# A change to a kernel

A Trainium2 kernel in raw Bass. Each change is traced through the code before it is run; then its result is given, and at the end why.

## The inputs

From the reference program:

~~~python
kernel_name = 'mk_decoder_postln_d2_seqx_r4_038e91'
~~~

The reference program's inputs, by name, type and shape:

~~~text
x: float32 [32, 256, 256]
ctx_1024: float32 [32, 77, 256]
mask_BxS2_ik0: int32 [32, 77]
L0_attn_Wq: float32 [256, 256]
L0_attn_bq: float32 [256]
L0_attn_Wk: float32 [256, 256]
L0_attn_bk: float32 [256]
L0_attn_Wv: float32 [256, 256]
L0_attn_bv: float32 [256]
L0_attn_Wo: float32 [256, 256]
L0_attn_bo: float32 [256]
L0_xattn_w_q: float32 [256, 256]
L0_xattn_w_kv: float32 [256, 512]
L0_xattn_w_proj: float32 [256, 256]
L0_xattn_b_proj: float32 [256]
L0_xattn_g_x: float32 [256]
L0_xattn_b_x: float32 [256]
L0_xattn_g_kv: float32 [256]
L0_xattn_b_kv: float32 [256]
L0_ffn_attn_mask: bool [1024, 1024]
L0_ffn_Wg: float32 [256, 16]
L0_ffn_Wq: float32 [16, 256, 64]
L0_ffn_bq: float32 [16, 64]
L0_ffn_Wkv: float32 [16, 256, 128]
L0_ffn_bkv: float32 [16, 128]
L0_ffn_Wo: float32 [16, 64, 256]
L0_ffn_bo: float32 [256]
L0_ffn_ln_g: float32 [256]
L0_ffn_ln_b: float32 [256]
L1_attn_g: float32 [256]
L1_attn_W_in: float32 [1024, 256]
L1_attn_W_out: float32 [256, 512]
L1_attn_conv_w: float32 [512, 4]
L1_attn_conv_b: float32 [512]
L1_attn_W_x: float32 [33, 512]
L1_attn_W_dt: float32 [512, 1]
L1_attn_b_dt: float32 [512]
L1_attn_A_log: float32 [512, 16]
L1_attn_D: float32 [512]
L1_xattn_Wq: float32 [256, 256]
L1_xattn_bq: float32 [256]
L1_xattn_Wk: float32 [256, 256]
L1_xattn_bk: float32 [256]
L1_xattn_Wv: float32 [256, 256]
L1_xattn_bv: float32 [256]
L1_xattn_Wo: float32 [256, 256]
L1_xattn_bo: float32 [256]
L1_ffn_w_gate: float32 [1024, 256]
L1_ffn_w_up: float32 [1024, 256]
L1_ffn_w_down: float32 [256, 1024]
~~~

## The kernel

This version passes the check below. Parts that the changes do not touch are left out, as marked.

~~~python
import concourse.bass as bass
from concourse import mybir
from contextlib import ExitStack
fp32 = mybir.dt.float32
bf16 = mybir.dt.bfloat16
i32 = mybir.dt.int32
ALU = mybir.AluOpType
ACT = mybir.ActivationFunctionType
AX = mybir.AxisListType
P = 128
B = 32
S = 256
D = 256
T = S // P
# ... lines 15 to 91 left out
        self.I = I = wd_d.shape[0]
# ... lines 93 to 105 left out
def linear_attention(nc, x_in, x_out, wqT, bq, wkvT, bkv, woT, bo, ident_d, blocks_d):
# ... lines 107 to 112 left out
    with Stage(nc, "la") as st:
# ... lines 114 to 151 left out
        xT_made, xT_copied = sem("xT_made"), sem("xT_copied")
# ... lines 153 to 169 left out
        def _(sp):
# ... lines 171 to 176 left out
            for p in range(2):
                sp.sem_inc(y_stored[p], 16)
# ... lines 179 to 190 left out
        def _(pe):
            def turn(j, b):
# ... lines 193 to 197 left out
                last.then_inc(xT_made, 1)
# ... lines 199 to 263 left out
        def _(act):
            def turned(j, b):
                act.wait_ge(xT_made, number(j, b) + 1)
                act.activation(xT[:, b % 2], pX[:, :, :], ACT.Copy).then_inc(xT_copied, 1)
            def attended(j, b):
                act.wait_ge(oT_made, number(j, b) + 1)
                act.activation(oT[:, b % 2], pO[:, :, :], ACT.Copy).then_inc(oT_copied, 1)
            def batch(this, nxt, before):
                n, p = number(*this) + 1, this[1] % 2
                act.wait_ge(q_made, n)
                for f in range(C):
                    last = act.activation(eq[:, p, f, :], pQ[:, f, :], ACT.Exp, bias=bq_c[:, f:f + 1])
# ... lines 276 to 287 left out
        def _(pool):
            def add_bias(j, b):
                pool.wait_ge(xT_made, number(j, b) + 1)
# ... lines 291 to 363 left out
def cross_attention(nc, name, x_in, x_out, ctx_d, wq_d, wkv_d, wo_d, bo_d, ident_d, heads_d,
# ... lines 365 to 373 left out
    with Stage(nc, name) as st:
# ... lines 375 to 444 left out
        xT_made, xT_copied, cT_made, cT_copied = sem("xT_made"), sem("xT_copied"), sem("cT_made"), sem("cT_copied")
# ... lines 446 to 477 left out
        def _(sp):
# ... lines 479 to 510 left out
            for p in range(2):
                sp.sem_inc(y_stored[p], 16)
# ... lines 513 to 527 left out
        def _(pe):
            def turn_x(j, b, before):
# ... lines 530 to 542 left out
                last.then_inc(xT_made, 1)
# ... lines 544 to 667 left out
        def _(act):
            def copy_x(j, b):
                act.wait_ge(xT_made, number(j, b) + 1)
                for c in range(C):
                    last = act.activation(xT[:, b % 2, c, :], pG[1][:, c * S:(c + 1) * S], ACT.Identity,
                                          **(dict(bias=norms[:, 1, c:c + 1], scale=norms[:, 0, c:c + 1]) if normed else {}))
                last.then_inc(xT_copied, 1)
            def copy_ctx(j, b):
                act.wait_ge(cT_made, number(j, b) + 1)
                for c in range(C):
                    last = act.activation(cT[:, b % 2, c, :], pG[1][:, c * CTX:(c + 1) * CTX], ACT.Identity,
                                          **(dict(bias=norms[:, 3, c:c + 1], scale=norms[:, 2, c:c + 1]) if normed else {}))
                last.then_inc(cT_copied, 1)
            def copy_q(j, b):
                act.wait_ge(q_made, number(j, b) + 1)
                for f in range(C):
                    last = act.activation(qT[:, b % 2, f, :], pG[0][:, f * S:(f + 1) * S], ACT.Identity, scale=0.25,
                                          **(dict(bias=bq4[:, f:f + 1]) if bq_d is not None else {}))
                last.then_inc(q_copied, 1)
            def copy_k(j, b):
                act.wait_ge(kv_made, number(j, b) + 1)
                for f in range(C):
                    last = act.activation(kT[:, b % 2, f, :], pG[1][:, f * CTX:(f + 1) * CTX], ACT.Identity,
                                          **(dict(bias=bqk[:, 1, f:f + 1]) if bk_d is not None else {}))
                last.then_inc(k_copied, 1)
            def copy_v(j, b):
# ... lines 694 to 696 left out
                last = act.activation(v[:, b % 2, :], pG[1][0:CTX, D:2 * D], ACT.Copy)
# ... lines 698 to 704 left out
            def turned(j, b, u):
                for h in range(2):
                    act.wait_ge(eT_made, 2 * unit_number(j, b, u) + (h + 1))
                    act.activation(eT[:, u // T, halves[h][0]:halves[h][-1] + 1, u % T, :], pE[h][:, 0:len(halves[h]), :],
                                   ACT.Copy).then_inc(eT_copied, 1)
            def copy_o(j, b, c):
                act.wait_ge(oT_made, 2 * number(j, b) + (c + 1))
                act.activation(oT[:, b % 2, c, :], pG[1][:, 0:S], ACT.Copy).then_inc(oT_ready, 1)
# ... lines 713 to 744 left out
            def norm_apply(j, b):
                p = b % 2
                act.wait_ge(n_rstd_ready, number(j, b) + 1)
                for t in range(T):
                    act.activation(xn[:, p, t, :], x[:, b, t, :], ACT.Identity, bias=n_shift[:, p, t:t + 1], scale=n_rstd[:, p, t:t + 1])
                act.activation(cn[:, p, :], cx[:, b, :], ACT.Identity, bias=n_shift[0:CTX, p, T:T + 1],
                               scale=n_rstd[0:CTX, p, T:T + 1]).then_inc(n_ready, 1)
            def finish(j, b):
# ... lines 753 to 755 left out
                for t in range(T):
                    last = act.activation(y[:, p, t, :], r[:, p, t, :], ACT.Identity, bias=shift[:, p, t:t + 1], scale=rstd[:, p, t:t + 1])
                last.then_inc(y_ready, 1)
            act.sem_inc(eT_copied, 2)
# ... lines 760 to 762 left out
            if bq_d is not None:
                act.wait_ge(bv_turned, 1)
                act.activation(bvT[:, :, :].rearrange("p c q -> p (c q)"), pG[0][:, 0:D], ACT.Copy).then_inc(bv_copied, 1)
                act.activation(bq4[:, :], bqk[:, 0, :], ACT.Copy, scale=0.25).then_inc(bq4_ready, 1)
# ... lines 767 to 783 left out
        def _(pool):
# ... lines 785 to 808 left out
            def add_bias(j, b):
                pool.wait_ge(n_ready if normed else xT_made, number(j, b) + 1)
# ... lines 811 to 849 left out
        def _(dve):
# ... lines 851 to 894 left out
            def residual(j, b):
# ... lines 896 to 901 left out
                dve.sem_inc(res_added, 1)
# ... lines 903 to 924 left out
            dve.sem_inc(setup_done, 1)
# ... lines 926 to 940 left out
def cross_attention_in_halves(nc, name, x_in, x_out, ctx_d, wq_d, wkv_d, wo_d, bo_d, ident_d, heads_d,
# ... lines 942 to 951 left out
    with Stage(nc, name) as st:
# ... lines 953 to 1022 left out
        xT_made, xT_copied, cT_made, cT_copied = sem("xT_made"), sem("xT_copied"), sem("cT_made"), sem("cT_copied")
# ... lines 1024 to 1056 left out
        def _(sp):
# ... lines 1058 to 1089 left out
            for p in range(2):
                sp.sem_inc(y_stored[p], 16)
# ... lines 1092 to 1108 left out
        def _(pe):
            def turn_x(j, b, before):
# ... lines 1111 to 1123 left out
                last.then_inc(xT_made, 1)
# ... lines 1125 to 1249 left out
        def _(act):
            def copy_x(j, b):
                act.wait_ge(xT_made, number(j, b) + 1)
                for c in range(C):
                    last = act.activation(xT[:, b % 2, c, :], pG[1][:, c * S:(c + 1) * S], ACT.Identity,
                                          **(dict(bias=norms[:, 1, c:c + 1], scale=norms[:, 0, c:c + 1]) if normed else {}))
                last.then_inc(xT_copied, 1)
            def copy_ctx(j, b):
                act.wait_ge(cT_made, number(j, b) + 1)
                for c in range(C):
                    last = act.activation(cT[:, b % 2, c, :], pG[1][:, c * CTX:(c + 1) * CTX], ACT.Identity,
                                          **(dict(bias=norms[:, 3, c:c + 1], scale=norms[:, 2, c:c + 1]) if normed else {}))
                last.then_inc(cT_copied, 1)
            def copy_q(j, b):
                act.wait_ge(q_made, number(j, b) + 1)
                for f in range(C):
                    last = act.activation(qT[:, b % 2, f, :], pG[0][:, f * S:(f + 1) * S], ACT.Identity, scale=0.25,
                                          **(dict(bias=bq4[:, f:f + 1]) if bq_d is not None else {}))
                last.then_inc(q_copied, 1)
            def copy_k(j, b):
                act.wait_ge(kv_made, number(j, b) + 1)
                for f in range(C):
                    last = act.activation(kT[:, b % 2, f, :], pG[1][:, f * CTX:(f + 1) * CTX], ACT.Identity,
                                          **(dict(bias=bqk[:, 1, f:f + 1]) if bk_d is not None else {}))
                last.then_inc(k_copied, 1)
            def copy_v(j, b):
# ... lines 1276 to 1278 left out
                last = act.activation(v[:, b % 2, :], pG[1][0:CTX, D:2 * D], ACT.Copy)
# ... lines 1280 to 1286 left out
            def turned(j, b, u):
                for h in range(2):
                    act.wait_ge(eT_made, 2 * unit_number(j, b, u) + (h + 1))
                    act.activation(eT[:, u // T, halves[h][0]:halves[h][-1] + 1, u % T, :], pE[h][:, 0:len(halves[h]), :],
                                   ACT.Copy).then_inc(eT_copied, 1)
            def copy_o(j, b, c):
                act.wait_ge(oT_made, 2 * number(j, b) + (c + 1))
                act.activation(oT[:, b % 2, c, :], pG[1][:, 0:S], ACT.Copy).then_inc(oT_ready, 1)
# ... lines 1295 to 1326 left out
            def norm_apply(j, b):
                p = b % 2
                act.wait_ge(n_rstd_ready, number(j, b) + 1)
                for t in range(T):
                    act.activation(xn[:, p, t, :], x[:, b, t, :], ACT.Identity, bias=n_shift[:, p, t:t + 1], scale=n_rstd[:, p, t:t + 1])
                act.activation(cn[:, p, :], cx[:, b, :], ACT.Identity, bias=n_shift[0:CTX, p, T:T + 1],
                               scale=n_rstd[0:CTX, p, T:T + 1]).then_inc(n_ready, 1)
            def finish(j, b):
# ... lines 1335 to 1337 left out
                for t in range(T):
                    last = act.activation(y[:, p, t, :], r[:, p, t, :], ACT.Identity, bias=shift[:, p, t:t + 1], scale=rstd[:, p, t:t + 1])
                last.then_inc(y_ready, 1)
            act.sem_inc(eT_copied, 2)
# ... lines 1342 to 1346 left out
            if bq_d is not None:
                act.activation(bq4[:, :], bqk[:, 0, :], ACT.Copy, scale=0.25).then_inc(bq4_ready, 1)
# ... lines 1349 to 1354 left out
            if bv_d is not None:
                act.wait_ge(bv_turned, 1)
                act.activation(bvT[:, :, :].rearrange("p c q -> p (c q)"), pG[0][:, 0:D], ACT.Copy).then_inc(bv_copied, 1)
# ... lines 1358 to 1366 left out
        def _(pool):
# ... lines 1368 to 1391 left out
            def add_bias(j, b):
                pool.wait_ge(n_ready if normed else xT_made, number(j, b) + 1)
# ... lines 1394 to 1432 left out
        def _(dve):
# ... lines 1434 to 1483 left out
            def residual(j, b):
# ... lines 1485 to 1490 left out
                dve.sem_inc(res_added, 1)
# ... lines 1492 to 1513 left out
            dve.sem_inc(setup_done, 1)
# ... lines 1515 to 1531 left out
def expert_attention(nc, x_in, x_out, wg_d, wq_d, wkv_d, wo_d, bqkv_d, bo_d, ln_d, ident_d, iota_d, posmask_d,
# ... lines 1533 to 1544 left out
    with Stage(nc, "ea") as outer:
# ... lines 1546 to 1577 left out
        with Stage(nc, "route") as st:
# ... lines 1579 to 1683 left out
            def _(act):
                for u in range(NU + GATHER):
                    if u < NU:
                        act.wait_ge(hT_made, u + 1)
                        act.activation(hT[:, u % 2], ph[u % 2][:, :, :, :], ACT.Copy).then_inc(hT_copied, 1)
# ... lines 1689 to 1692 left out
                    if u >= GATHER:
                        v = u - GATHER
                        act.wait_ge(slots_made, v + 1)
                        act.activation(hg[:, :, 2 * SP * v:2 * SP * (v + 1)],
                                       pg[v % 2][:, :, :, :, :].rearrange("p c k t s -> p (c k) (t s)"),
                                       ACT.Copy).then_inc(slots_copied, 1)
# ... lines 1699 to 1740 left out
        with Stage(nc, "expert") as st:
# ... lines 1742 to 1824 left out
            def _(act):
                def keys(e):
                    act.wait_ge(k_made, e + 1)
                    act.activation(k_sb[:, e % 2], pk[:, :, :], ACT.Identity, bias=bkq[:, e, 0:1]).then_inc(k_ready, 1)
                def values(e):
                    act.wait_ge(v_made, e + 1)
                    at_least(act, av_ready, e - 1)
                    act.activation(v_sb[:, e % 2], pw[:, :, :], ACT.Identity, bias=bv[:, e, 0:1]).then_inc(v_ready, 1)
                def expo(e):
                    act.wait_ge(max_ready, e + 1)
                    act.activation(prob[:, e % 2, :], pa[0:4, :], ACT.Exp, bias=nmax[:, e % 2:e % 2 + 1],
                                   accum_out=rsum[:, e % 2:e % 2 + 1]).then_inc(exp_done, 1)
                def output(e):
                    act.wait_ge(out_made, e + 1)
                    for c in range(C):
                        last = act.activation(of_expert(c, e), po[:, :, c, :], ACT.Identity, bias=bo[:, c:c + 1])
# ... lines 1841 to 1891 left out
        with Stage(nc, "scatter") as st:
# ... lines 1893 to 1954 left out
            def _(act):
                def stage(k):
                    act.activation(slots[:, k % 2].rearrange("p t k s -> p k t s"),
                                   hg[:, :, 2 * SP * k:2 * SP * (k + 1)].rearrange("p k (t s) -> p k t s", t=2),
                                   ACT.Copy).then_inc(slots_ready, 1)
                def copy(k):
                    act.wait_ge(turn_made, k + 1)
                    for t in range(2):
                        last = act.activation(turned[:, k % 2, t], pt[2 * (k % 2) + t][:, :, :], ACT.Copy)
                    last.then_inc(turn_copied, 1)
                def normalise(out, src, n, which, ready):
                    for t in range(2):
                        at = 2 * which + t
                        last = act.activation(out[:, t, :], src[:, t, :], ACT.Identity, bias=shift[:, n % 2, at:at + 1],
                                              scale=rstd[:, n % 2, at:at + 1])
# ... lines 1970 to 2047 left out
def mamba(nc, x_in, x_out, ct_dram, g_d, win_d, wout_d, conv_d, wx_d, dtp_d, alog_d, ident_d):
# ... lines 2049 to 2053 left out
    TT = GB * T
# ... lines 2055 to 2059 left out
    with Stage(nc, "ma") as st:
# ... lines 2061 to 2078 left out
        xr = sb("xr", [P, TT, D])
# ... lines 2080 to 2107 left out
        py = ps("py", [P, TT, DI])
# ... lines 2109 to 2115 left out
        xT_made, xT_copied, in_made, conv_done = sem("xT_made"), sem("xT_copied"), sem("in_made"), sem("conv_done")
# ... lines 2117 to 2154 left out
        def _(sp):
            def load_x(g):
                sp.dma_start(x[:, :, :], xf_in[g]).then_inc(x_loaded, 16)
            def load_xr(g):
                sp.dma_start(xr[:, :, :], xf_in[g]).then_inc(xr_loaded, 16)
# ... lines 2160 to 2169 left out
            def group(g, par, first, last):
                for s in range(N):
                    if s == 1 and not last and not (type(g) is int and g + 2 >= NG):
                        sp.wait_ge(xT_made, 2 * g + 4)
# ... lines 2174 to 2194 left out
            sp.sem_inc(y_stored, 32)
            sp.sem_inc(ct_stored, 16)
            sp.wait_ge(xT_made, 2)
# ... lines 2198 to 2206 left out
        def _(pe):
            def turn_x(n, c):
# ... lines 2209 to 2215 left out
                last.then_inc(xT_made, 1)
# ... lines 2217 to 2294 left out
            def project_out(g, t, piece):
# ... lines 2296 to 2301 left out
                if piece == 0:
                    pe.matmul(out, twice[:, :], xr[:, t, :], start=True, stop=False)
# ... lines 2304 to 2379 left out
        def _(act):
            link = Chain(act, act_chain, 0)
            def copy_z(n, par, t, src=pm[1]):
# ... lines 2383 to 2385 left out
                act.activation(sz[:, par, t, :], src[:, :], ACT.Copy).then_inc(z_copied, 1)
# ... lines 2387 to 2390 left out
            def copy_xT(n, c):
                act.wait_ge(xT_made, 2 * n + (c + 1))
                act.activation(xnT[:, c, :], pm[c][:, :], ACT.Copy, scale=gain[:, c:c + 1]).then_inc(xT_copied, 1)
            def first_tap(n, par, f, src=pm[0]):
                act.wait_ge(in_made, IC * n + (f + 1))
                act.activation(xc[:, par, f, :], src[:, :], ACT.Identity, bias=conv[:, f, 4:5], scale=conv[:, f, 3:4]).then_inc(tap_ready, 1)
# ... lines 2397 to 2402 left out
            def copy_parameters(n):
                act.wait_ge(ct_made, n + 1)
                act.wait_ge(ct_stored, 16 * n + 16)
                act.activation(ct[0:2 * N + 1, :], pm[0][0:2 * N + 1, :], ACT.Copy).then_inc(ct_copied, 1)
            def copy_b(n, par):
                act.wait_ge(b_made, n + 1)
                act.activation(b_t[:, par], pm[0][:, :].rearrange("p (t k) -> p t k", t=TT)[:, :, 1:N + 1], ACT.Copy).then_inc(b_copied, 1)
            def step_size(n, par, half):
# ... lines 2411 to 2414 left out
                for c in (2 * half, 2 * half + 1):
                    act.activation(dt[:, par, c, :], pm[0][:, :], ACT.Relu, bias=dtp[:, 1, c:c + 1], scale=dtp[:, 0, c:c + 1])
                    last = act.activation(av[:, c, :], pm[0][:, :], ACT.Abs, bias=dtp[:, 1, c:c + 1], scale=dtp[:, 0, c:c + 1])
                last.then_inc(l_used, 1)
            def step_exp(n, half):
                act.wait_ge(l_used, 2 * n + (half + 1))
                act.activation(av[:, 2 * half:2 * half + 2, :], av[:, 2 * half:2 * half + 2, :], ACT.Exp, scale=-1.0).then_inc(w_ready, 1)
# ... lines 2422 to 2424 left out
            def copy_uT(n, par, c):
                act.wait_ge(uT_made, IC * n + (c + 1))
                act.activation(uT[:, par, :, c * P:(c + 1) * P], pm[0][:, :].rearrange("p (t d) -> p t d", t=TT),
                               ACT.Copy).then_inc(uT_copied, 1)
            def copy_gated(g, t):
                act.wait_ge(yv_made, TT * g + (t + 1))
                act.activation(yv[:, :, t * P:(t + 1) * P], pm[1][:, :].rearrange("p (c t) -> p c t", c=IC),
                               ACT.Copy).then_inc(yv_copied, 1)
            def scale_b(g, par, s):
# ... lines 2434 to 2437 left out
                for t in range(TT - DVE_TILES.get(s, 0) - POOL_TILES.get(s, 0)):
                    last = act.activation(bu[:, s % 2, t, :], uT[:, par, t, :], ACT.Copy, scale=b_t[:, par, t, s:s + 1])
                last.then_inc(bu_ready, 1)
            def decay(g, par, s):
                for c in range(IC):
# ... lines 2443 to 2445 left out
                    act.activation(a[:, s % 2, c, :].rearrange("p (b t) -> p b t", b=GB)[:, :, 1:S],
                                   dt[:, par, c, :].rearrange("p (b t) -> p b t", b=GB)[:, :, 1:S],
                                   ACT.Exp, scale=A[:, c, s:s + 1]).then_inc(a_ready, 1)
# ... lines 2449 to 2505 left out
            link(act.activation(A[:, :, :], A[:, :, :], ACT.Copy, scale=-1.0))
# ... lines 2507 to 2534 left out
        def _(pool):
# ... lines 2536 to 2540 left out
            def rms_diagonal(n):
                link.wait()
                if not (type(n) is int and n == 0):
                    pool.wait_ge(xT_made, 2 * n)
# ... lines 2545 to 2589 left out
            pool.sem_inc(multiplied, 2 * IC)
            pool.sem_inc(summed, 2 * IC)
# ... lines 2592 to 2601 left out
        def _(dve):
# ... lines 2603 to 2714 left out
            dve.sem_inc(setup_done, 1)
            dve.sem_inc(bu_turned, 2 * IC)
            dve.sem_inc(scanned, 8)
            dve.sem_inc(gated, TT)
# ... lines 2719 to 2738 left out
def bit_ffn(nc, x_in, x_out, weights_ahead):
    ident, wgu_f, wd_f, wsum, I = (weights_ahead.ident, weights_ahead.wgu_f, weights_ahead.wd_f, weights_ahead.wsum,
                                   weights_ahead.I)
    IC = I // P
    ROUND = 12582912.0
    FLOOR = 1e-5
    NT = 2 * B
    XB = 8
    BT = 2 * XB
    with Stage(nc, "ff") as st:
# ... lines 2749 to 2759 left out
        x = sb("x", [P, XB, T, D])
        xtop = sb("xtop", [P, 4, T])
        xunit = sb("xunit", [P, 4, T])
        xscale = sb("xscale", [P, 4, T])
        fgu = sb("fgu", [P, 4, T, 2])
        xr = sb("xr", [P, T, D])
# ... lines 2766 to 2784 left out
        x_loaded = [sem(f"x_loaded{b}") for b in range(XB)]
        y_stored = [sem(f"y_stored{p}") for p in range(2)]
        xs_ready, fgu_ready, xr_ready, w_clipped = sem("xs_ready"), sem("fgu_ready"), sem("xr_ready"), sem("w_clipped")
        xT_made, xT_copied = sem("xT_made"), sem("xT_copied")
# ... lines 2789 to 2807 left out
        def batch_count(tile):
            j, k = tile
            return XB * j + (k // 2 + 1)
# ... lines 2811 to 2814 left out
        def _(sp):
            for b in range(XB):
                sp.dma_start(x[:, b], batch_tiles(x_in, b)).then_inc(x_loaded[b], 16)
            for p in range(2):
                sp.sem_inc(y_stored[p], 16)
            def store(j, b):
                sp.wait_ge(y_ready, BT * j + 2 * (b + 1))
                sp.dma_start(batch_tiles(x_out, XB * j + b), y[:, b % 2]).then_inc(y_stored[b % 2], 16)
            with sp.Fori(0, TURNS - 1) as j:
                for b in range(XB):
                    store(j, b)
                    sp.dma_start(x[:, b], batch_tiles(x_in, XB * j + (b + XB))).then_inc(x_loaded[b], 16)
            for b in range(XB):
                store(TURNS - 1, b)
            for p in range(2):
                sp.wait_ge(y_stored[p], 16 * (B // 2 + 1))
        @block.tensor
        def _(pe):
            def is_first(tile):
                return type(tile[0]) is int and tile == (0, 0)
            def project(tile, m, out, done):
                k = tile[1]
                if is_first(tile):
                    pe.wait_ge(w_ready, m + 1)
                for half in range(2):
                    for c in range(C):
                        last = pe.matmul(out[:, half * 512:(half + 1) * 512], xT[:, k // 2 % 2, k % 2, c, :],
                                         wgu[:, m, c, half * 512:(half + 1) * 512], start=(c == 0), stop=(c == C - 1))
                last.then_inc(done, 1)
            def down(tile):
                k = tile[1]
                pe.wait_ge(hT_copied, count(tile))
                pe.wait_ge(d_scaled, count(tile))
                if is_first(tile):
                    pe.wait_ge(w_ready, 3)
                for c in range(IC):
                    last = pe.matmul(pd[:, 0:D], hT[:, k % 2, c, :], wd[:, c, :], start=(c == 0), stop=(c == IC - 1))
                last.then_inc(down_made, 1)
            def turn_x(tile):
                pe.wait_ge(xr_ready, batch_count(tile))
                for t in range(T):
                    for c in range(C):
                        last = pe.transpose(px[:, t, c, :], xr[:, t, c * P:(c + 1) * P], ident[:, :])
                last.then_inc(xT_made, 1)
            def turn_h(tile):
                k = tile[1]
                pe.wait_ge(hr_ready, count(tile))
                for c in range(IC):
                    last = pe.transpose(ph[:, c, :], hr[:, k % 2, c * P:(c + 1) * P], ident[:, :])
                last.then_inc(hT_made, 1)
            def slot(odd, n_2, n_1, n, n1, n2, n3, n4):
                if n1 is not None:
                    if not odd or n1[1] % 2 == 0:
                        pe.wait_ge(xT_copied, batch_count(n1))
                    pe.wait_ge(g_ready, count(n1))
                    project(n1, 0, pgate, gate_made)
                if n_2 is not None:
                    down(n_2)
                if n1 is not None:
                    pe.wait_ge(h_ready, count(n1))
                    project(n1, 1, pup, up_made)
                if not odd and n2 is not None:
                    turn_x(n2)
                if n_1 is not None:
                    turn_h(n_1)
            pe.wait_ge(ones_ready, 1)
            pe.matmul(pd[:, 0:3], ones[:, :], wsum[:, :], start=True, stop=True).then_inc(wtotal_made, 1)
            lead(slot, -4, -3, -2)
            lead(slot, -1)
            tiles(pe, slot)
        @block.scalar
        def _(act):
            def gate(tile):
                k = tile[1]
                if k % 2 == 0:
                    act.wait_ge(fgu_ready, batch_count(tile))
                act.wait_ge(gate_made, count(tile))
                act.activation(g[:, k % 2], pgate[:, :], ACT.Silu, scale=fgu[:, k // 2 % 4, k % 2, 0:1]).then_inc(g_ready, 1)
            def scale_down(tile):
                k = tile[1]
                act.wait_ge(down_made, count(tile))
                act.wait_ge(fd_ready, count(tile))
                act.wait_ge(r_ready, count(tile))
                act.activation(scaled[:, k % 2], pd[:, 0:D], ACT.Copy, scale=fd[:, k % 4:k % 4 + 1]).then_inc(d_scaled, 1)
            def scale_h(tile):
                k = tile[1]
# ... lines 2901 to 2928 stand in the diff
                    copy_x(n2)
                if n_1 is not None:
                    copy_h(n_1)
            def weight(m):
                w, q = weights[m]
                act.wait_ge(w_clipped, m + 1)
                act.activation(q, w, ACT.Copy, bias=-ROUND).then_inc(w_ready, 1)
            act.activation(warm[:, :], wsum[:, 0:1], ACT.Silu)
            act.sem_inc(g_ready, 1)
            act.sem_inc(d_scaled, 1)
            weight(0)
            lead(slot, -4, -3, -2)
            weight(1)
            lead(slot, -1)
            weight(2)
            tiles(act, slot)
        @block.gpsimd
        def _(pool):
            def factors_x(tile):
                m = tile[1] // 2
                pool.wait_ge(xs_ready, batch_count(tile))
                pool.tensor_tensor(fgu[:, m % 4], xunit[:, m % 4, :].unsqueeze(2).broadcast_to([P, T, 2]),
                                   wmean[:, 0:2].unsqueeze(1).broadcast_to([P, T, 2]), ALU.mult).then_inc(fgu_ready, 1)
            def factor_d(tile):
                k = tile[1] % 4
                pool.wait_ge(hs_ready, count(tile))
                pool.tensor_tensor(fd[:, k:k + 1], hunit[:, k:k + 1], wmean[:, 2:3], ALU.mult).then_inc(fd_ready, 1)
            def residual(tile):
                k = tile[1]
                pool.wait_ge(d_scaled, count(tile) + 1)
                pool.tensor_tensor(r[:, k % 4, :], scaled[:, k % 2], x[:, k // 2, k % 2, :], ALU.add).then_inc(r_ready, 1)
            def finish(tile):
                j, k = tile
                q, b = k % 4, k // 2
                pool.wait_ge(var_ready, count(tile))
                if k % 2 == 0:
                    pool.wait_ge(y_stored[b % 2], 16 * (XB // 2) * j + 16 * (b // 2 + 1))
                link(pool.tensor_tensor(veps[:, q:q + 1], mv[:, q, 1:2], eps[:, :], ALU.add))
                link(pool.tensor_tensor(rstd[:, q:q + 1], veps[:, q:q + 1], minus_half[:, :], ALU.pow))
                pool.tensor_tensor(pool_spacer[:, :], eps[:, :], eps[:, :], ALU.add)
                pool.tensor_scalar(y[:, b % 2, k % 2, :], r[:, q, :], mv[:, q, 0:1], rstd[:, q:q + 1],
                                   ALU.subtract, ALU.mult).then_inc(y_ready, 1)
            def slot(odd, n_2, n_1, n, n1, n2, n3, n4):
                if n_2 is not None:
                    residual(n_2)
                if n is not None:
                    factor_d(n)
                if n_2 is not None:
                    finish(n_2)
                if not odd and n4 is not None:
                    factors_x(n4)
            link = Chain(pool, pool_chain, 2 * BT)
            pool.memset(eps[:, :], LN_EPS)
            link(pool.memset(minus_half[:, :], -0.5))
            pool.sem_inc(r_ready, 2)
            pool.wait_ge(wmean_ready, 1)
            lead(slot, -4, -3, -2, -1)
            tiles(pool, slot, link)
        @block.vector
        def _(dve):
            def unit_and_scale(unit, scale, top):
                link(dve.tensor_scalar(unit, top, FLOOR, 1.0 / 127.0, ALU.max, ALU.mult))
                return dve.reciprocal(scale, unit)
            def top_x(tile):
                j, k = tile
                m = k // 2
# ... lines 2995 to 3000 stand in the diff
                dve.wait_ge(g_ready, count(tile) + 1)
                dve.wait_ge(up_made, count(tile))
                link(dve.scalar_tensor_tensor(out=h[:, k % 2], in0=pup[:, :], scalar=fgu[:, k // 2 % 4, k % 2, 1:2], in1=g[:, k % 2],
                                              op0=ALU.mult, op1=ALU.mult))
                dve.sem_inc(h_ready, 1)
                link(dve.tensor_reduce(htop[:, q:q + 1], h[:, k % 2], AX.X, ALU.max, apply_absolute_value=True))
                unit_and_scale(hunit[:, q:q + 1], hscale[:, q:q + 1], htop[:, q:q + 1]).then_inc(hs_ready, 1)
            def moments(tile):
                q = tile[1] % 4
                dve.wait_ge(r_ready, count(tile) + 2)
                link(dve.bn_stats(stats[:, q, :], r[:, q, :]))
                dve.memset(spacer[:, :], 0.0)
                dve.bn_aggr(mv[:, q, :], stats[:, q, :]).then_inc(var_ready, 1)
# ... lines 3014 to 3019 stand in the diff
                    top_x(n4)
            link = Chain(dve, chain, 5 * BT)
            def weight(m):
                w, _ = weights[m]
                link(dve.tensor_scalar(w, w, wscale[:, m:m + 1], ROUND, ALU.mult, ALU.add))
                dve.tensor_scalar(w, w, ROUND - 1.0, ROUND + 1.0, ALU.max, ALU.min).then_inc(w_clipped, 1)
            dve.memset(ones[:, :], 1.0).then_inc(ones_ready, 1)
            dve.wait_ge(wtotal_made, 1)
            link(dve.tensor_scalar(wmean[:, :], pd[:, 0:3], 1.0 / (I * D), FLOOR, ALU.mult, ALU.max))
# ... lines 3029 to 3034 stand in the diff
            lead(slot, -2, -1)
            weight(2)
            tiles(dve, slot, link)
STAGES = 6
def decoder(nc, a, out):
    scratch = [nc.dram_tensor(f"act{n}", [B, S, D], fp32, kind="Internal").ap() for n in range(6)]
    acts = [a["x"], *scratch][:STAGES] + [out]
    linear_attention(nc, acts[0], acts[1], a["L0_attn_WqT"], a["L0_attn_bq"], a["L0_attn_WkvT"], a["L0_attn_bkv"],
                     a["L0_attn_WoT"], a["L0_attn_bo"], a["ident"], a["head_blocks"])
    if STAGES > 1:
        cross_attention(nc, "xa0", acts[1], acts[2], a["ctx"], a["L0_xattn_wq"], a["L0_xattn_wkv"], a["L0_xattn_wproj"],
                        a["L0_xattn_bproj"], a["ident"], a["head_columns"], mask_d=a["mask"],
                        norms_d=[a["L0_xattn_" + n] for n in ("g_x", "b_x", "g_kv", "b_kv")])
    if STAGES > 2:
        expert_attention(nc, acts[2], acts[3], a["L0_ffn_Wg"], a["L0_ffn_Wq"], a["L0_ffn_Wkv"], a["L0_ffn_Wo"], a["L0_ffn_bqkv"],
                         a["L0_ffn_bo"], a["L0_ffn_ln"], a["ident"], a["batch_iota"], a["position_mask"], a["sum4"], a["pick4"])
    if STAGES > 3:
        ct_dram = nc.dram_tensor("ma_ct_dram", [2, 33, 2 * S], fp32, kind="Internal").ap()
        mamba(nc, acts[3], acts[4], ct_dram, a["L1_attn_g"], a["L1_attn_WinT"], a["L1_attn_WoutT"], a["L1_attn_conv"],
              a["L1_attn_WxT"], a["L1_attn_dtp"], a["L1_attn_Alog"], a["ident"])
    if STAGES > 4:
        with Stage(nc, "fw") as fw:
            ffn_weights = FeedForwardWeights(fw, a["L1_ffn_wguT"], a["L1_ffn_wdT"], a["ident"])
            cross_attention_in_halves(nc, "xa1", acts[4], acts[5], a["ctx"], a["L1_xattn_WqT"], a["L1_xattn_WkvT"], a["L1_xattn_WoT"],
                                      a["L1_xattn_bo"], a["ident"], a["head_columns"], bq_d=a["L1_xattn_bq"],
                                      bk_d=a["L1_xattn_bk"], bv_d=a["L1_xattn_bv"], ffn_weights=ffn_weights)
            if STAGES > 5:
                bit_ffn(nc, acts[5], acts[6], ffn_weights)
def kernel(**inputs):
    import numpy as _np
    import concourse.bacc as _bacc
    from concourse import mybir as _mybir
    from concourse.bass_utils import run_bass_kernel_spmd as _run
    def columns(v):
        return v.reshape(-1, P).T
    src = {name: _np.asarray(a) for name, a in inputs.items()}
    lay = {"x": src["x"]}
    lay["L0_attn_WqT"] = src["L0_attn_Wq"].T
    lay["L0_attn_bq"] = columns(src["L0_attn_bq"])
    lay["L0_attn_WkvT"] = _np.concatenate([src["L0_attn_Wk"].T, src["L0_attn_Wv"].T], axis=1)
    lay["L0_attn_bkv"] = _np.concatenate([src["L0_attn_bk"], src["L0_attn_bv"]])
    lay["L0_attn_WoT"] = src["L0_attn_Wo"].T
    lay["L0_attn_bo"] = src["L0_attn_bo"]
    lay["ctx"] = src["ctx_1024"]
    lay["mask"] = src["mask_BxS2_ik0"]
    lay["L0_xattn_wq"], lay["L0_xattn_wkv"], lay["L0_xattn_wproj"] = src["L0_xattn_w_q"], src["L0_xattn_w_kv"], src["L0_xattn_w_proj"]
    lay["L0_xattn_bproj"] = src["L0_xattn_b_proj"]
    for n in ("g_x", "b_x", "g_kv", "b_kv"):
        lay["L0_xattn_" + n] = columns(src["L0_xattn_" + n])
    lay["L1_xattn_WqT"] = src["L1_xattn_Wq"].T
    lay["L1_xattn_WkvT"] = _np.concatenate([src["L1_xattn_Wk"].T, src["L1_xattn_Wv"].T], axis=1)
    lay["L1_xattn_WoT"] = src["L1_xattn_Wo"].T
    lay["L1_xattn_bq"], lay["L1_xattn_bk"] = columns(src["L1_xattn_bq"]), columns(src["L1_xattn_bk"])
    lay["L1_xattn_bv"], lay["L1_xattn_bo"] = src["L1_xattn_bv"], src["L1_xattn_bo"]
    for n in ("Wg", "Wq", "Wkv", "Wo"):
        lay["L0_ffn_" + n] = src["L0_ffn_" + n]
    bqkv = _np.zeros((H, P, 2), _np.float32)
    bqkv[:, :, 0] = src["L0_ffn_bkv"]
    bqkv[:, 0:64, 1] = src["L0_ffn_bq"]
    lay["L0_ffn_bqkv"] = bqkv
    lay["L0_ffn_bo"] = columns(src["L0_ffn_bo"])
    lay["L0_ffn_ln"] = _np.stack([src["L0_ffn_ln_g"], src["L0_ffn_ln_b"]])
    lay["L1_attn_g"] = columns(src["L1_attn_g"])
    lay["L1_attn_WinT"], lay["L1_attn_WoutT"], lay["L1_attn_WxT"] = src["L1_attn_W_in"].T, src["L1_attn_W_out"].T, src["L1_attn_W_x"].T
    lay["L1_attn_conv"] = _np.concatenate([src["L1_attn_conv_w"], src["L1_attn_conv_b"][:, None]], 1).reshape(-1, P, 5).transpose(1, 0, 2)
    lay["L1_attn_dtp"] = _np.stack([columns(v) for v in (src["L1_attn_W_dt"][:, 0], src["L1_attn_b_dt"], src["L1_attn_D"])], axis=1)
    lay["L1_attn_Alog"] = src["L1_attn_A_log"].reshape(-1, P, src["L1_attn_A_log"].shape[1]).transpose(1, 0, 2)
    lay["L1_ffn_wguT"] = _np.stack([src["L1_ffn_w_gate"].T, src["L1_ffn_w_up"].T])
    lay["L1_ffn_wdT"] = src["L1_ffn_w_down"].T
    lay["ident"] = _np.eye(P, dtype=_np.float32)
    lay["batch_iota"] = _np.tile(_np.arange(B, dtype=_np.float32), (P, 1))
    lay["position_mask"] = _np.kron(_np.eye(P // B), _np.ones((B, 1))).astype(_np.float32)
    lay["sum4"] = _np.tile(_np.eye(4, P, dtype=_np.float32), (64, 1, 1))
    lay["pick4"] = _np.repeat(_np.eye(4, dtype=_np.float32)[:, :, None], P, axis=2)
    lay["head_columns"] = _np.tile(_np.kron(_np.eye(P // 2 // DH), _np.ones((DH, 1))), (2, 1)).astype(_np.float32)
    lay["head_blocks"] = _np.kron(_np.eye(P // DH), _np.ones((DH, DH))).astype(_np.float32)
    nc = _bacc.Bacc("TRN2", target_bir_lowering=False, num_devices=1)
    arrays, args = {}, {}
    for name, a in lay.items():
        arrays[f"in_{name}"] = a = _np.ascontiguousarray(a)
# ... lines 3115 to 3119 left out
~~~

## The check

Each version is built for the chip and then run in the instruction-level simulator with its race detector on. The run must end, and the outputs must be finite and agree with the reference within bounds. A version can fail by a data race, a semaphore race, a deadlock, NaN or inf, wrong values, a read of memory that it has not written, or a refusal by the build. The simulator fills memory that was never written with NaN and refuses most reads of bytes that still belong to an earlier tile. The race detector takes semaphore waits and drains, with what follows from them, as order. Queue order serves between TensorE's matmuls and transposes, except in the row-tile case below; on another engine it does not order a compute instruction's write after an earlier compute instruction's read, whatever the distance. It also counts as data races, when nothing orders them, two engines on one PSUM bank and 32-partition quadrant, reads included; two matmuls from different row tiles of one tiling mode into one bank and quadrant; and two Pool instructions in which different Q7 cores both read or both write the same 16 partitions, the cores being counted from each operand's start partition. A wait on an engine's compute instruction covers its earlier compute instructions. Most reads of SBUF or PSUM bytes last written under another tensor's name are refused, padding included.

## Change 1, to the kernel above

~~~diff
--- before.py
+++ after.py
@@ -2901,28 +2901,19 @@
                 act.wait_ge(hs_ready, count(tile))
                 act.activation(hr[:, k % 2], h[:, k % 2], ACT.Copy, scale=hscale[:, k % 4:k % 4 + 1],
                                bias=ROUND).then_inc(hr_ready, 1)
-            def scale_x(tile):
-                k = tile[1]
-                m = k // 2
-                act.wait_ge(xs_ready, batch_count(tile))
-                for t in range(T):
-                    last = act.activation(xr[:, t], x[:, m % XB, t], ACT.Copy, scale=xscale[:, m % 4, t:t + 1], bias=ROUND)
-                last.then_inc(xr_ready, 1)
             def copy_h(tile):
                 k = tile[1]
                 act.wait_ge(hT_made, count(tile))
                 act.activation(hT[:, k % 2], ph[:, :, :], ACT.Copy, bias=-ROUND).then_inc(hT_copied, 1)
             def copy_x(tile):
                 k = tile[1]
-                act.wait_ge(xT_made, batch_count(tile))
+                act.wait_ge(xT_made, batch_count(tile) + 1)
                 act.activation(xT[:, k // 2 % 2], px[:, :, :, :], ACT.Copy, bias=-ROUND).then_inc(xT_copied, 1)
             def slot(odd, n_2, n_1, n, n1, n2, n3, n4):
                 if n1 is not None:
                     gate(n1)
                 if n_2 is not None:
                     scale_down(n_2)
-                if odd and n3 is not None:
-                    scale_x(n3)
                 if n is not None:
                     scale_h(n)
                 if not odd and n2 is not None:
@@ -2995,6 +2986,12 @@
                 dve.wait_ge(x_loaded[m], 16 * j + 16)
                 link(dve.tensor_reduce(xtop[:, m % 4], x[:, m], AX.X, ALU.max, apply_absolute_value=True))
                 unit_and_scale(xunit[:, m % 4], xscale[:, m % 4], xtop[:, m % 4]).then_inc(xs_ready, 1)
+            def scale_x(tile):
+                m = tile[1] // 2
+                dve.wait_ge(xT_made, batch_count(tile))
+                for t in range(T):
+                    last = dve.tensor_scalar(xr[:, t], x[:, m % XB, t], xscale[:, m % 4, t:t + 1], ROUND, ALU.mult, ALU.add)
+                last.then_inc(xr_ready, 1)
             def hidden(tile):
                 k = tile[1]
                 q = k % 4
@@ -3014,6 +3011,8 @@
             def slot(odd, n_2, n_1, n, n1, n2, n3, n4):
                 if n is not None:
                     hidden(n)
+                if odd and n3 is not None:
+                    scale_x(n3)
                 if n_2 is not None:
                     moments(n_2)
                 if not odd and n4 is not None:
@@ -3029,6 +3028,7 @@
             dve.sem_inc(wmean_ready, 1)
             link(dve.reciprocal(wscale[:, :], wmean[:, :]))
             dve.sem_inc(h_ready, 1)
+            dve.sem_inc(xT_made, 1)
             weight(0)
             lead(slot, -4, -3)
             weight(1)
~~~

### Trace

1. Hunk by hunk.
   - ACT: `scale_x` is removed (reads `x`, `xscale`; writes `xr`; waits `xs_ready`; increments `xr_ready`).
   - ACT: `copy_x` waits `xT_made` at `batch_count(tile) + 1`.
   - ACT slot: the odd-slot call goes.
   - DVE: a new `scale_x` uses two `tensor_scalar` on the same buffers, waits `xT_made >= batch_count(tile)`, and increments `xr_ready`.
   - DVE slot: odd slots call `scale_x(n3)` after `hidden(n)`.
   - DVE setup: `dve.sem_inc(xT_made, 1)`.

2. Counts on `xT_made`. After the setup increment it is 1, and turn k makes it k + 1. `copy_x` for batch 1 (`batch_count` = 1) waits 2, which is turn 1. For j=1, k=0 the batch count is 9, so it waits 10, turn 9. For the last batch of 32 it waits 33. All match.

3. Can a PE increment stand in for the DVE one? The first `turn_x` needs `xr_ready >= 1`. That comes from the new `scale_x`, which itself waits `xT_made >= 1` after the DVE increment. The two incrementers are therefore ordered, and no semaphore race appears here.

4. `xr` is a single buffer `[P, T, D]`. Batch 2's `scale_x` waits `xT_made >= 2`, so turn 1 has finished reading `xr`. Batch 9 waits 9, which is turn 8. The write after read is ordered by that wait.

5. Does the DVE queue now block PE in a circle? Take odd slot n = 5. `hidden(5)` needs `up_made` for tile 5, made in PE slot 4. `scale_x(8)` needs the turn of tile 6's batch, at the end of the even branch of PE slot 4. That turn needs `h_ready` from `hidden(4)`, already issued, and `xr_ready` from the preceding odd slot. No cycle shows in the printed lines.

6. `x` reuse. The reload of `x[:, b]` waits `y_ready` for that batch. Behind it stand `down`, the projections, `turn_x` and `xr_ready`, so the DVE read has ended. The new read's data has landed because `top_x` waited `x_loaded[m]` earlier on the same queue. Operand legality: `xr` and `x` are SBUF tensors, the scalar is a `[P, 1]` slice, and ROUND is an immediate; this form already serves `weight`. Rounding in multiply then add may differ from ACT's fused form only near ties.

7. The removed block took `act.wait_ge(xs_ready, batch_count(tile))` with it. Who now orders `xscale`? Its writer is `return dve.reciprocal(scale, unit)`, with `.then_inc(xs_ready, 1)` in `top_x` and no `link`. The `link` in `unit_and_scale` is on the earlier `tensor_scalar`, so it does not cover the reciprocal. The new reader waits only on `xT_made`.

8. Steady state first. Even slot 4 ends with `top_x(8)`; odd slot 5 begins with `hidden(5)`, whose `link(...)` calls follow the reciprocal. `link` is taken to increment and wait at once, since `dve.sem_inc(h_ready, 1)` relies on it; the class itself is left out. A wait on a later DVE instruction covers the reciprocal, so here the read is ordered.

9. Now the lead slots, `lead(slot, -4, -3)`; the body of `lead` is left out, but the names `n_2` to `n4` and the arguments give the offsets. Slot -4 is even with n4 = 0, so `top_x(0)` runs last and writes `xscale[:, 0]`. Slot -3 is odd with n = -3, so `hidden` is skipped; n3 = 0, so `scale_x(0)` comes next. Its wait is `xT_made >= 1`, met by the setup increment before `top_x(0)` was issued. The instruction after the reciprocal is thus `tensor_scalar(xr[:, 0], ..., xscale[:, 0, 0:1], ...)`, without a wait on the reciprocal or an intervening DVE operation.

10. Does queue order save it? "VectorE: DVE Perf Modes" in the Trainium skill says the drain does not make a same-engine read after write safe, and reports that a `[P,1]` statistic used as the next operation's scalar is read stale. The detector accepts waits and drains. The same adjacency returns in slots -2 and -1: `top_x` for batch 2, then `scale_x` with `xT_made >= 2`, which speaks of turn 1 only.

11. Weighing. Counts, `xr`, `x` and progress close. The unordered `xscale` write and read is present on every schedule at the first batch, before any output is made. Stale or unwritten scale values could follow, but the race would be met first. The forecast is a data race.

Verdict before the run: it fails with a data race (chance of passing: 6 in 100).

### Result

The version failed with a data race.

~~~text
RaceCondition: Single-core race (core 0)
READ(ff_xscale) without proper synchronization with prior op WRITE(ff_xscale) which is DVE instruction #4682, but this READ is only synchronized with DVE instructions through #4681.
Prior Instruction I-27745 : DVE Reciprocal wait:S[ff_chain]>=5 out=[dt.float32@ff_xscale_set:[[8, 128], [1, 2]]] in=[dt.float32@ff_xunit_set:[[8, 128], [1, 2]]]  update:S[ff_xs_ready]++1
Current Instruction I-27747 : DVE TensorScalarPtr wait:S[ff_xT_made]>=1 out=[dt.float32@ff_xr_set:[[512, 128], [1, 256]]] in=[dt.float32@ff_x_set:[[4096, 128], [1, 256]], dt.float32@ff_xscale_set:[[8, 128], [1, 1]], 12582912] op0=AluOpType.mult reverse0=False op1=AluOpType.add reverse1=False apply_transpose=False is_tensor_scalar_addr=False is_scalar_tensor_tensor=False is_tensor_tensor_scan=False negate_second_output=False 
~~~

## Trying a fix

Step 9 found it: DVE #4682, reciprocal I-27745, writes `ff_xscale`; I-27747 reads it behind only `ff_xT_made` >= 1, ordered through #4681. `scale_x` must wait for the reciprocal's `xs_ready` at `batch_count(tile)`, which serves every batch and leaves the `Chain` count alone.

~~~diff
--- before.py
+++ after.py
@@ -2989,4 +2989,5 @@
             def scale_x(tile):
                 m = tile[1] // 2
+                dve.wait_ge(xs_ready, batch_count(tile))
                 dve.wait_ge(xT_made, batch_count(tile))
                 for t in range(T):
~~~

Batch number `batch_count(tile)` raises `xs_ready` to exactly that count in the slot before, on the same queue, so the wait is met and covers the reciprocal in lead and loop slots alike. No semaphore total changes. The remaining risks are a second race hidden by the first and DVE rounding twice where ACT rounded once; the printed orders of `xr`, `x` and `px` hold, so both look small. Chance of passing: 90 in 100.

The patched version passed the check.

The run confirms that `scale_x`, with the added wait, passes as a whole; the patched version was not run on a chip. The patch cures the fault: the scalar's reader now waits for the reciprocal that writes it. The move to DVE stays, and only the freedom to start before that completion is given up. The printed lines show no other place to mend. The forecast's doubts about a hidden race and double rounding did not come true in the check.

## Why change 1 failed

The deciding rule is in the Trainium skill, "VectorE: DVE Perf Modes": the drain does not make a same-engine read after write safe. In the passing kernel ACT's `act.wait_ge(xs_ready, batch_count(tile))` ordered the read across engines. That page measured a `[P,1]` `tensor_reduce` result read stale as the next operation's scalar. A chip would likely be harmed alike; this pair was not run there.

The trace in hindsight. The forecast was right. Steps 7 and 9 decided it. The recount agrees with the `xT_made` waits of 2, 10 and 33 for batches 1, 9 and 32, and with `scale_x(0)` at 1. Steps 8 and 9 rested on the left-out bodies of `Chain` and `lead`; the run's waits on `ff_chain` and `ff_xT_made` support the readings used for the first batch. The second adjacency, in slots -2 and -1, was not reached by the failing run, and the added wait covers it too. The pass of the patched version settles the doubts of steps 2 to 6 about counts, `xr`, `x` and progress for the checker.

To carry over. When a reader moves onto its producer's engine, check that a wait or a drain still covers the instruction that writes what it reads, above all in lead-in slots where the linked work that usually stands between them is skipped.
